# A change to a kernel

A Trainium2 kernel in raw Bass. Each change is traced through the code before it is run; then its result is given, and at the end why.

## The inputs

From the reference program:

~~~python
kernel_name = 'mk_gnn_resnorm_d4_gnn_r8_2c1adf'
~~~

The reference program's inputs, by name, type and shape:

~~~text
x: float32 [6250, 128]
src: int32 [106250]
dst: int32 [106250]
edge_attr_128: float32 [106250, 128]
edge_type_4: int32 [106250]
edge_weight: float32 [106250]
L0_gnn_u: float32 [64, 128]
L0_gnn_W1a: float32 [256, 256]
L0_gnn_b1a: float32 [256]
L0_gnn_W1b: float32 [256, 128]
L0_gnn_b1b: float32 [128]
L0_gnn_W2a: float32 [384, 256]
L0_gnn_b2a: float32 [256]
L0_gnn_W2b: float32 [256, 128]
L0_gnn_b2b: float32 [128]
L1_gnn_W: float32 [128, 128]
L1_gnn_b: float32 [128]
L1_gnn_Wr: float32 [128, 128]
L1_gnn_br: float32 [128]
L1_gnn_gamma: float32 [128]
L1_gnn_beta: float32 [128]
L2_gnn_W: float32 [128, 128]
L2_gnn_b: float32 [128]
L3_gnn_W1: float32 [4, 128, 128]
L3_gnn_root1: float32 [128, 128]
L3_gnn_b1: float32 [128]
L3_gnn_W2: float32 [4, 128, 128]
L3_gnn_root2: float32 [128, 128]
L3_gnn_b2: float32 [128]
~~~

## The kernel

This version passes the check below. Parts that the changes do not touch are left out, as marked.

~~~python
from contextlib import ExitStack
import numpy as np
import concourse.bass as bass
from concourse import mybir
P = 128
N = 6250
E = 106250
F = 128
HID = 256
RELS = 4
U = 4
SLOTS = 4
GE = U * P
ITERS = -(-E // (GE * SLOTS))
GROUPS = ITERS * SLOTS
TILES = GROUPS * U
# ... lines 17 to 22 stand in the diff
NP = CHUNKS * CH
NT = NP // P
SUB = CH // 2
ACC = NP + WIN
PRIME_SLOT = SLOTS
PRIME_BANK = 2
PRIME_PAIR = 4
EPS = 1e-5
F32 = mybir.dt.float32
BF16 = mybir.dt.bfloat16
I32 = mybir.dt.int32
U32 = mybir.dt.uint32
ALU = mybir.AluOpType
ACT = mybir.ActivationFunctionType
AX_X = mybir.AxisListType.X
def gnn(nc, x_rows, x_cols, src, dst, first, etype, eweight, ea_cols, u0, W1a, b1a, W1b, b1b, W2a, b2a, W2b, b2b,
        gW, gb, gWr, gbr, gamma, beta, mW, mb, rW1, rroot1, rb1, rW2, rroot2, rb2, out):
    with ExitStack() as ctx:
        def sb(name, shape, dt=F32):
            return ctx.enter_context(nc.sbuf_tensor(name, shape, dt))
        def sem(name):
            return ctx.enter_context(nc.semaphore(name))
        def sems(name, n):
            return [sem(f"{name}{i}") for i in range(n)]
        tables = [nc.dram_tensor("table_pre", [NP, HID], F32).ap(),
                  nc.dram_tensor("table_gcn", [NP, F], F32).ap(),
                  nc.dram_tensor("table_mean", [NP, F], F32).ap(),
                  nc.dram_tensor("table_rel1", [NP * RELS, F], F32).ap(),
                  nc.dram_tensor("table_rel2", [NP * RELS, F], F32).ap()]
        acc = sb("acc", [P, 3, ACC])
        rest = acc[:, 1, 0:NP]
        X = sb("X", [P, NT, F])
        srci = sb("srci", [P, TILES + SLOTS * U], I32)
        reli = sb("reli", [P, TILES + SLOTS * U], I32)
        dstf = sb("dstf", [P, TILES])
        local = sb("local", [P, TILES])
        src_lo = sb("src_lo", [P, TILES])
        src_hi = sb("src_hi", [P, TILES])
# ... lines 61 to 67 stand in the diff
        iota_b = sb("iota_b", [P, P], BF16)
        ones_b = sb("ones_b", [P, P], BF16)
        zeros_b = sb("zeros_b", [P, P], BF16)
        w1a = sb("w1a", [P, 2, HID])
        w1b = sb("w1b", [P, 2, F])
        w2a = sb("w2a", [P, 3, HID])
        w2b = sb("w2b", [P, 2, F])
        w_gcn = sb("w_gcn", [P, F])
        w_res = sb("w_res", [P, F])
        w_mean = sb("w_mean", [P, F])
        w_rel = [sb("w_rel1", [P, RELS, F]), sb("w_rel2", [P, RELS, F])]
        w_root = [sb("w_root1", [P, F]), sb("w_root2", [P, F])]
        bias = sb("bias", [P, 16])
        B1B, B2A0, B2A1, GB, GBR, GAMMA, BETA, MB, RB1, RB2, U0 = range(11)
        b1a_row = sb("b1a_row", [P, HID])
        b2b_row = sb("b2b_row", [P, F])
        c2 = sb("c2", [P, 2])
        stat = sb("stat", [P, 32])
        MINL, MAXL, SLOW, FAST, STEP, WOFF, EPSC, NMEAN, SSQ, VAR, RSTD, SCALE, SHIFT, WMIN, WMAX, WNEG, RNDS, STDB, WMAXP, WNEGP = range(20)
        roundsi = sb("roundsi", [1, 1], I32)
        dsc = sb("dsc", [P, NT])
        dtmp = sb("dtmp", [P, NT])
        bn = sb("bn", [P, 2, CT, 6])
# ... lines 91 to 95 left out
        def view(at, *shape):
            size = int(np.prod(shape))
            names = "abc"[:len(shape)]
            return work[:, at:at + size].rearrange(
                f"p ({' '.join(names)}) -> p {' '.join(names)}", **dict(zip(names, shape)))
        gat = view(0, SLOTS, U, HID)
        hid = view(4096, SLOTS, U * HID)
        ea = view(8192, SLOTS, GE)
# ... lines 104 to 112 left out
        pre_rows = view(4096, 2, CT, HID)
# ... lines 114 to 119 left out
        staging_a = work[:, 0:TILES].bitcast(I32)
        staging_b = work[:, 1024:1024 + TILES].bitcast(I32)
        staging_c = work[:, 2048:2048 + GROUPS].bitcast(I32)
        staging_d = work[:, 3072:3072 + TILES].bitcast(I32)
        staging_e = work[:, 10240:10240 + TILES]
        bank = [ctx.enter_context(nc.psum_tensor(f"bank{i}", [P, 512], F32)) for i in range(8)]
        HIST = 6
        s_idx, s_param, s_weight = sem("s_idx"), sem("s_param"), sem("s_weight")
        s_const, s_ident, s_prep, s_vote, s_all = sem("s_const"), sem("s_ident"), sem("s_prep"), sem("s_vote"), sem("s_all")
# ... lines 129 to 131 left out
        gathered = [sems(f"gathered{p}_", SLOTS) for p in range(5)]
        hot_ready, seg_done, accumulated = sems("hot_ready", 5), sems("seg_done", 5), sems("accumulated", 5)
# ... lines 134 to 137 left out
        ea_ready = sems("ea_ready", SLOTS)
        pre_done, pre_added, relu_done = sem("pre_done"), sem("pre_added"), sem("relu_done")
        block = ctx.enter_context(nc.Block())
        def chunks(eng, body):
            body(0, 0, False)
            body(1, 1, False)
            with eng.Fori(1, CHUNKS // 2 - 1) as it:
                body(it * 2, 0, False)
                body(it * 2 + 1, 1, False)
# ... lines 147 to 150 left out
        def cols(k, sub=None):
            return bass.ds(k * CH, CH) if sub is None else bass.ds(k * CH + sub * SUB, SUB)
        def node_rows(table, k):
            return table.rearrange("(t p) c -> p t c", p=P)[:, bass.ds(k * CT, CT), :]
# ... lines 155 to 165 left out
        def start_act_loads(act):
            act.dma_start(staging_a, dst).then_inc(s_idx, 16)
            act.dma_start(staging_c, first.partition_broadcast(P)).then_inc(s_idx, 16)
# ... lines 169 to 174 left out
            act.dma_start(bias[:, B2A1:B2A1 + 1], b2a[F:HID].rearrange("(f o) -> f o", o=1)).then_inc(s_param, 16)
# ... lines 176 to 188 left out
        def start_pe(pe):
            pe.wait_ge(s_weight, 32)
            def body(k, s, last):
                pe.wait_ge(xT0_ready[s], (k - s) * 8 + 16)
                if later(k, 1):
                    pe.wait_ge(y_added, k * 3)
                for t in range(CT):
                    mm = pe.matmul(bank[t // 2][:, t % 2 * HID:(t % 2 + 1) * HID], xT0[:, s, t * P:(t + 1) * P],
                                   w1a[:, 0, :], start=True, stop=True)
                mm.then_inc(y_done, 1)
            chunks(pe, body)
        def start_dve_rows(dve):
            dve.wait_ge(s_weight, 32)
            def body(k, s, last):
                for b in range(3):
                    n = 2 if b < 2 else 1
                    dve.wait_ge(y_done, k + 1)
                    if later(k, 2):
                        dve.wait_ge(table_stored[0][s], (k - s) * 8)
                    dve.tensor_tensor(pre_rows[:, s, 2 * b:2 * b + n, :],
                                      bank[b][:, 0:n * HID].rearrange("p (t h) -> p t h", t=n),
                                      b1a_row[:, :].unsqueeze(1).broadcast_to([P, n, HID]), ALU.add).then_inc(y_added, 1)
            chunks(dve, body)
        def start_act_store(act):
            def body(k, s, last):
# ... lines 214 to 219 stand in the diff
            pool.memset(ones_b[:, :], 1.0).then_inc(s_const, 1)
# ... lines 221 to 226 stand in the diff
            pool.wait_ge(s_vote, 3)
            RMAX = bass.bass_isa.ReduceOp.max
            pool.partition_all_reduce(stat[:, SLOW:SLOW + 1], stat[:, MAXL:MAXL + 1], P, RMAX).then_inc(s_all, 1)
            pool.partition_all_reduce(stat[:, WMAX:WMAX + 1], stat[:, WMAXP:WMAXP + 1], P, RMAX).then_inc(s_all, 1)
            pool.partition_all_reduce(stat[:, WNEG:WNEG + 1], stat[:, WNEGP:WNEGP + 1], P, RMAX).then_inc(s_all, 1)
        def start_dve(dve):
            n = [0]
            def done(ins):
# ... lines 235 to 241 stand in the diff
            done(dve.tensor_copy(dstf[:, :], staging_a))
            done(dve.tensor_copy(firstf[:, :], staging_c))
            done(dve.tensor_tensor(local[:, :].rearrange("p (g u) -> p g u", u=U),
                                   dstf[:, :].rearrange("p (g u) -> p g u", u=U),
                                   firstf[:, :].unsqueeze(2).broadcast_to([P, GROUPS, U]), ALU.subtract))
            done(dve.tensor_reduce(stat[:, MINL:MINL + 1], local[:, :], AX_X, ALU.min))
            done(dve.tensor_reduce(stat[:, MAXL:MAXL + 1], local[:, :], AX_X, ALU.max))
            done(dve.tensor_scalar(stat[:, MINL:MINL + 1], stat[:, MINL:MINL + 1], -1.0, None, ALU.mult))
            done(dve.tensor_scalar(stat[:, MAXL:MAXL + 1], stat[:, MAXL:MAXL + 1], 1.0 - WIN, stat[:, MINL:MINL + 1],
                                   ALU.add, ALU.max))
            done(dve.tensor_reduce(stat[:, WMAXP:WMAXP + 1], staging_e, AX_X, ALU.max))
            done(dve.tensor_reduce(stat[:, WMIN:WMIN + 1], staging_e, AX_X, ALU.min))
            done(dve.tensor_scalar(stat[:, WNEGP:WNEGP + 1], stat[:, WMIN:WMIN + 1], -1.0, None, ALU.mult))
            dve.sem_inc(s_vote, 3)
            done(dve.tensor_scalar(reli[:, 0:TILES], srci[:, 0:TILES], 7, None, ALU.logical_shift_right))
            done(dve.tensor_copy(src_hi[:, :], reli[:, 0:TILES]))
            done(dve.tensor_scalar(staging_d, srci[:, 0:TILES], P - 1, None, ALU.bitwise_and))
            done(dve.tensor_copy(src_lo[:, :], staging_d))
            done(dve.scalar_tensor_tensor(reli[:, 0:TILES], srci[:, 0:TILES], float(RELS), staging_b, ALU.mult, ALU.add))
            done(dve.tensor_copy(reli[:, TILES:], reli[:, 0:SLOTS * U]))
            dve.wait_ge(s_all, 3)
            done(dve.tensor_scalar(stat[:, SLOW:SLOW + 1], stat[:, SLOW:SLOW + 1], 0.0, None, ALU.is_gt))
# ... lines 264 to 271 left out
        def load_rounds(eng):
            eng.wait_ge(s_rounds, 1)
            return eng.value_load(roundsi[0:1, 0:1], min_val=1, max_val=WINDOWS)
        def groups(eng, rounds, body, each_round=None):
            with eng.Fori(0, rounds) as r:
                if each_round:
                    each_round(r)
                with eng.Fori(0, ITERS) as it:
                    m = r * ITERS + it
                    body(it, m, m * SLOTS)
        def idx_of(p):
            return reli if p >= 3 else srci
        def pass_act_first(act, p, rounds):
            if p:
                act.wait_ge(idx_ready[p - 1], rounds * GROUPS + SLOTS)
# ... lines 287 to 292 left out
        def next_idx(act, p, it, m, q):
            act.wait_ge(gathered[p][q], (m + 1) * 16 * U)
            act.sem_inc(gate, 1)
            act.copy(slot_idx[:, q, :], idx_of(p)[:, bass.ds((it * SLOTS + SLOTS + q) * U, U)]).then_inc(idx_ready[p], 1)
        def pass_pool(pool, p, rounds):
            width = HID if p == 0 else F
            for s in table_stored[p]:
                pool.wait_ge(s, STORED)
                pool.sem_inc(gate, 1)
            def body(it, m, n):
                for q in range(SLOTS):
                    pool.wait_ge(idx_ready[p], n + q + 1)
                    pool.sem_inc(gate, 1)
                    if p == 0:
                        pool.wait_ge(relu_done, (n + q) * 2 + 2)
                    else:
                        pool.wait_ge(seg_done[p], n + q + 1)
                    pool.sem_inc(gate, 1)
                    for u in range(U):
                        pool.indirect_dma_start(
                            gat[:, q, u, 0:width], None, tables[p],
                            bass.IndirectOffsetOnAxis(ap=slot_idx[:, q, u:u + 1].bitcast(U32), axis=0),
                        ).then_inc(gathered[p][q], 16)
            groups(pool, rounds, body)
        def round_setup(dve, p, r):
            s = setup_step[p]
            dve.wait_ge(s, r * 4 + 1)
            dve.tensor_scalar(base[:, :], firstf[:, :], stat[:, FAST:FAST + 1], stat[:, WOFF:WOFF + 1],
                              ALU.mult, ALU.add).then_inc(s, 1)
            dve.wait_ge(s, r * 4 + 2)
# ... lines 323 to 334 stand in the diff
            ins = dve.tensor_tensor(hot[:, q, :].rearrange("p (u w) -> p u w", u=U),
                                    iota[:, 0:WIN].unsqueeze(1).broadcast_to([P, U, WIN]),
                                    mine.unsqueeze(2).broadcast_to([P, U, WIN]), ALU.is_equal)
            if p == 0:
                dve.tensor_tensor(hot_hi[:, q, :, :], iota[:, 0:NT].unsqueeze(1).broadcast_to([P, U, NT]),
                                  src_hi[:, bass.ds((it * SLOTS + q) * U, U)].unsqueeze(2).broadcast_to([P, U, NT]),
                                  ALU.is_equal)
                for u in range(U):
                    ins = dve.tensor_scalar(hot_lo[:, q, u, :], iota_b[:, :],
                                            src_lo[:, bass.ds((it * SLOTS + q) * U + u, 1)], None, ALU.is_equal)
            ins.then_inc(hot_ready[p], 1)
        def weighted_hot(dve, p, it, n, q):
            dve.wait_ge(seg_done[p], n + q + 1)
            for u in range(U):
                t = (it * SLOTS + q) * U + u
                ins = dve.tensor_scalar(hot[:, q, u * WIN:(u + 1) * WIN], iota[:, 0:WIN], local[:, bass.ds(t, 1)],
                                        ew[:, bass.ds(t, 1)], ALU.is_equal, ALU.mult)
            ins.then_inc(hot_ready[p], 1)
# ... lines 353 to 360 stand in the diff
            dve.sem_inc(accumulated[p], PRIME_BANK)
            dve.memset(stat[:, WOFF:WOFF + 1], 0.0).then_inc(setup_step[p], 1)
            if p == 0:
# ... lines 364 to 396 stand in the diff
            dve.wait_ge(accumulated[p], rounds * GROUPS + PRIME_BANK)
            dve.sem_inc(pass_done[p], 1)
        def segment_sum(pe, p, n, q):
            pe.wait_ge(hot_ready[p], n + q + 1)
            pe.wait_ge(accumulated[p], n + q + 1)
            into = bank[4 + q % 2]
            if p:
                for u in range(U):
                    mm = pe.matmul(into[:, 0:WIN], gat[:, q, u, 0:F], hot[:, q, u * WIN:(u + 1) * WIN],
                                   start=(u == 0), stop=(u == U - 1))
            else:
                for c in range(2):
                    for u in range(U):
                        pe.matmul(into[:, c * WIN:(c + 1) * WIN], hid[:, q, u * HID + c * F:u * HID + (c + 1) * F],
                                  hot[:, q, u * WIN:(u + 1) * WIN], start=(u == 0), stop=(u == U - 1))
                upper = hot[:, q, :].bitcast(BF16).rearrange("p (u w t) -> p u w t", u=U, t=2)
                for u in range(U):
                    pe.matmul(into[:, 2 * WIN:3 * WIN], ones_b[:, :], upper[:, u, :, 1], start=(u == 0), stop=(u == U - 1))
                for u in range(U):
                    mm = pe.matmul(bank[HIST][:, 0:NT], hot_lo[:, q, u, :], hot_hi[:, q, u, :], start=False, stop=False,
                                   skip_group_check=True)
            mm.then_inc(seg_done[p], 1)
        def pass_pe(pe, p, rounds):
# ... lines 420 to 450 stand in the diff
            act.preload_act_table(ACT.Relu)
            def body(it, m, n):
                for q in range(SLOTS):
                    for h in range(2):
                        act.wait_ge(pre_added, (n + q) * 2 + h + 1 + PRIME_PAIR)
                        act.wait_ge(seg_done[0], n + q + 1)
                        act.activation(hid[:, q, h * 2 * HID:(h + 1) * 2 * HID],
                                       gat[:, q, 2 * h:2 * h + 2, :].rearrange("p u c -> p (u c)"),
                                       ACT.Relu).then_inc(relu_done, 1)
                    next_idx(act, 0, it, m, q)
            groups(act, rounds, body)
        def pass_act(act, p, rounds):
            def body(it, m, n):
                for q in range(SLOTS):
                    next_idx(act, p, it, m, q)
            groups(act, rounds, body)
        def pass0_sp(sp, rounds):
            def body(it, m, n):
                for q in range(SLOTS):
                    sp.wait_ge(pre_done, (n + q) * 2 + 2)
                    sp.sem_inc(gate, 1)
                    sp.dma_start(ea[:, q, :], ea_cols[:, bass.ds((it * SLOTS + q) * GE, GE)]).then_inc(ea_ready[q], 16)
            groups(sp, rounds, body)
        def norm_stats(dve, step, k, s):
            for j in range(CT):
                ins = dve.bn_stats(bn[:, s, j, :], tsum[:, s, j, :])
            ins.then_inc(step, 1)
            dve.wait_ge(step, k * 4 + 1)
# ... lines 479 to 481 left out
            ins.then_inc(step, 1)
        def norm_root(act, step, root, k, s):
            act.wait_ge(step, k * 4 + 2)
            act.activation(std[:, s * CT:(s + 1) * CT], mv[:, s * CT:(s + 1) * CT, 1], ACT.Sqrt,
                           bias=stat[:, EPSC:EPSC + 1]).then_inc(root, 1)
        def norm_apply(dve, step, root, k, s, to):
            dve.wait_ge(root, k + 1)
            dve.reciprocal(rstd[:, s * CT:(s + 1) * CT], std[:, s * CT:(s + 1) * CT]).then_inc(step, 1)
            dve.wait_ge(step, k * 4 + 3)
# ... lines 491 to 493 left out
            ins.then_inc(step, 1)
        def x_row(k):
            return lambda j: X[:, bass.ds(k * CT + j, 1), :].rearrange("p o f -> p (o f)")
        def two_banks(a, b):
            return ((0, 3, bank[a][:, 0:3 * F]), (3, 2, bank[b][:, 0:2 * F]))
        def turn(pe, tile_of, a, b):
            for t0, n, into in two_banks(a, b):
                for j in range(n):
                    mm = pe.transpose(into[:, j * P:(j + 1) * P], tile_of(t0 + j), ident[:, :])
            return mm
        def xT_tile(s):
            return lambda t: xT[:, s, t * P:(t + 1) * P]
        def add_x(dve, k, s, a, b, done):
            for t0, n, b_ in two_banks(a, b):
                dve.tensor_tensor(tsum[:, s, t0:t0 + n, :], b_.rearrange("p (t f) -> p t f", f=F),
                                  X[:, bass.ds(k * CT + t0, n), :], ALU.add).then_inc(done, 1)
# ... lines 510 to 513 left out
        (n0_mean, n0_agg, n0_aggT, n0_hid, n0_relu, n0_out, n0_step, n0_root, n0_pre, n0_bias, n0_rows, n0_c2, n0_deg,
         n0_sum) = (sem(f"n0_{x}") for x in ("mean", "agg", "aggT", "hid", "relu", "out", "step", "root", "pre", "bias", "rows",
# ... lines 516 to 533 left out
        def node0_pe(pe):
# ... lines 535 to 537 left out
            for c in range(2):
                mm = pe.matmul(bank[7][:, c:c + 1], w2a[:, 2, c * F:(c + 1) * F], bias[:, U0:U0 + 1], start=True, stop=True)
            mm.then_inc(n0_c2, 1)
            def agg(k, s):
# ... lines 542 to 544 left out
                for sub in range(2):
                    for c in range(2):
                        mm = pe.matmul(bank[sub][:, 0:SUB], w1b[:, c, :],
                                       mean[:, s, c * CH + sub * SUB:c * CH + (sub + 1) * SUB], start=(c == 0), stop=(c == 1))
                mm.then_inc(n0_agg, 1)
            def body(k, s, last):
# ... lines 551 to 553 left out
                for c in range(2):
                    for sub in range(2):
                        pe.matmul(bank[2 + 2 * c + sub][:, 0:SUB], w2a[:, 0, c * F:(c + 1) * F],
                                  xT[:, s, sub * SUB:(sub + 1) * SUB], start=True, stop=False)
                pe.wait_ge(n0_aggT, k * 2 + 2)
                for c in range(2):
                    for sub in range(2):
                        mm = pe.matmul(bank[2 + 2 * c + sub][:, 0:SUB], w2a[:, 1, c * F:(c + 1) * F],
                                       aggT[:, s, sub * SUB:(sub + 1) * SUB], start=False, stop=True)
                mm.then_inc(n0_hid, 1)
# ... lines 564 to 570 left out
                for t0, n, into in two_banks(6, 7):
                    for j in range(n):
                        for c in range(2):
                            at = c * CH + (t0 + j) * P
                            mm = pe.matmul(into[:, j * F:(j + 1) * F], h2T[:, s, at:at + P], w2b[:, c, :],
                                           start=(c == 0), stop=(c == 1))
                mm.then_inc(n0_out, 1)
            agg(0, 0)
            chunks(pe, body)
        def node0_act(act):
# ... lines 581 to 584 left out
            def body(k, s, last):
                act.wait_ge(n0_hid, k + 1)
                for c in range(2):
                    for sub in range(2):
                        act.activation(h2T[:, s, c * CH + sub * SUB:c * CH + (sub + 1) * SUB],
                                       bank[2 + 2 * c + sub][:, 0:SUB], ACT.Relu, bias=c2[:, c:c + 1]).then_inc(n0_relu, 1)
                norm_root(act, n0_step, n0_root, k, s)
                act.wait_ge(n0_step, k * 4 + 4)
                if later(k, 2):
                    act.wait_ge(table_stored[1][s], (k - s) * 8)
                act.sem_inc(gate, 1)
                for j in range(CT):
                    ins = act.activation(rows[:, s, j, :], x_row(k)(j), ACT.Copy, scale=dsc[:, bass.ds(k * CT + j, 1)])
                ins.then_inc(n0_rows, 1)
            chunks(act, body)
        def node0_dve(dve):
            dve.wait_ge(s_param, PARAMS)
            dve.wait_ge(n0_c2, 1)
            dve.tensor_tensor(c2[:, :], bank[7][:, 0:2], bias[:, B2A0:B2A1 + 1], ALU.add)
            dve.tensor_scalar(dsc[:, :], bank[HIST][:, 0:NT], 1.0, None, ALU.max).then_inc(n0_deg, 1)
# ... lines 605 to 620 left out
            def body(k, s, last):
                dve.wait_ge(n0_agg, k + 1)
                if later(k, 2):
                    dve.wait_ge(n0_hid, k - 1)
                for sub in range(2):
                    half = slice(sub * SUB, (sub + 1) * SUB)
                    dve.scalar_tensor_tensor(aggT[:, s, half], ratio[:, s, half], bias[:, B1B:B1B + 1], bank[sub][:, 0:SUB],
                                             ALU.mult, ALU.add).then_inc(n0_aggT, 1)
                if not last:
                    means(k + 1, 1 - s)
                dve.wait_ge(n0_out, k + 1)
                add_x(dve, k, s, 6, 7, n0_sum)
                dve.wait_ge(n0_sum, k * 2 + 2)
                dve.tensor_tensor(tsum[:, s, :, :], tsum[:, s, :, :], b2b_row[:, :].unsqueeze(1).broadcast_to([P, CT, F]),
                                  ALU.add).then_inc(n0_bias, 1)
                dve.wait_ge(n0_bias, k + 1)
                norm_stats(dve, n0_step, k, s)
                norm_apply(dve, n0_step, n0_root, k, s, x_row(k))
            means(0, 0)
            chunks(dve, body)
        r1_row, r1_turn, r1_xT, r1_mm, r1_relu = (sem(f"r1_{x}") for x in ("row", "turn", "xT", "mm", "relu"))
        def side1_pe(pe):
            def body(k, s, last):
                pe.wait_ge(r1_row, k + 1)
                if later(k, 1):
                    pe.wait_ge(r1_xT, k * 2)
                turn(pe, lambda t: rows[:, s, t, :], 0, 1).then_inc(r1_turn, 1)
                pe.wait_ge(r1_xT, k * 2 + 2)
                if later(k, 1):
                    pe.wait_ge(r1_relu, k * 2)
                for sub in range(2):
                    mm = pe.matmul(bank[2 + sub][:, 0:SUB], w_res[:, :], xT[:, s, sub * SUB:(sub + 1) * SUB], start=True, stop=True)
                mm.then_inc(r1_mm, 1)
            chunks(pe, body)
        def side1_act(act):
# ... lines 656 to 659 left out
            def body(k, s, last):
                if later(k, 2):
                    act.wait_ge(r1_turn, k - 1)
                    act.sem_inc(gate, 1)
                act.activation(rows[:, s, :, :], X[:, bass.ds(k * CT, CT), :], ACT.Copy).then_inc(r1_row, 1)
                act.wait_ge(r1_turn, k + 1)
                if later(k, 2):
                    act.wait_ge(r1_mm, k - 1)
                for t0, n, b in two_banks(0, 1):
                    act.activation(xT[:, s, t0 * P:(t0 + n) * P], b, ACT.Copy).then_inc(r1_xT, 1)
                act.wait_ge(r1_mm, k + 1)
                act.sem_inc(gate, 1)
                for sub in range(2):
                    act.activation(rest[:, cols(k, sub)], bank[2 + sub][:, 0:SUB], ACT.Relu,
                                   bias=bias[:, GBR:GBR + 1]).then_inc(r1_relu, 1)
            chunks(act, body)
        (n1_rs, n1_mean, n1_mm, n1_relu, n1_y, n1_bn, n1_c, n1_u, n1_turn, n1_sum, n1_step, n1_root, n1_one) = (
            sem(f"n1_{x}") for x in ("rs", "mean", "mm", "relu", "y", "bn", "c", "u", "turn", "sum", "step", "root", "one"))
        def node1_pool(pool):
            clear_sums(pool, 1, n1_mean)
        def node1_act(act):
            act.wait_ge(pass_done[1], 1)
            act.preload_act_table(ACT.Sqrt)
            def body(k, s, last):
                if later(k, 2):
                    act.wait_ge(n1_mean, k - 1)
                    act.sem_inc(gate, 1)
                act.activation(rdeg[:, s, :], acc[:, 2, cols(k)], ACT.Sqrt).then_inc(n1_rs, 1)
                if later(k, 1):
                    after(k - 1, 1 - s)
                if last:
                    after(k, s)
            def after(k, s):
# ... lines 693 to 695 left out
                for sub in range(2):
                    ins = act.activation(aggT[:, s, sub * SUB:(sub + 1) * SUB], bank[2 * s + sub][:, 0:SUB], ACT.Relu,
# ... lines 698 to 708 left out
        def node1_pe(pe):
            pe.wait_ge(pass_done[1], 1)
            def body(k, s, last):
                pe.wait_ge(n1_mean, k + 1)
                if later(k, 2):
                    pe.wait_ge(n1_relu, k - 1)
                for sub in range(2):
                    mm = pe.matmul(bank[2 * s + sub][:, 0:SUB], w_gcn[:, :], mean[:, s, sub * SUB:(sub + 1) * SUB],
                                   start=True, stop=True)
                mm.then_inc(n1_mm, 1)
# ... lines 719 to 731 left out
            def body(k, s, last):
                if not last:
                    scaled(k + 1, 1 - s)
                dve.wait_ge(n1_relu, k + 1)
                dve.tensor_tensor(rest[:, cols(k)], rest[:, cols(k)], aggT[:, s, :], ALU.add).then_inc(n1_y, 1)
# ... lines 737 to 768 left out
        def node1_sp(sp):
            def store(k, s, last):
                sp.wait_ge(n1_step, k * 4 + 4)
                sp.sem_inc(gate, 1)
                sp.dma_start(node_rows(tables[2], k), X[:, bass.ds(k * CT, CT), :]).then_inc(table_stored[2][s], 16)
            chunks(sp, store)
        BY_ACT, BY_DVE = (0, 2), (1, 3, 4)
        class Rel:
            def __init__(self, name):
                self.xT, self.root_mm, self.root, self.mm, self.by_act, self.by_dve = (
                    sem(f"{name}_{x}") for x in ("xT", "root_mm", "root", "mm", "by_act", "by_dve"))
        rel1, rel2 = Rel("rel1"), Rel("rel2")
        def rel_pe(pe, i, rel, k, s, parts):
            pe.wait_ge(rel.xT, k * parts + parts)
            for sub in range(2):
                mm = pe.matmul(bank[sub][:, 0:SUB], w_root[i][:, :], xT[:, s, sub * SUB:(sub + 1) * SUB], start=True, stop=True)
            mm.then_inc(rel.root_mm, 1)
            for t in range(CT):
# ... lines 787 to 791 left out
                pe.matmul(bank[3 + t][:, :], xT[:, s, t * P:(t + 1) * P], w_rel[i][:, :, :].rearrange("p r f -> p (r f)"),
                          start=True, stop=True).then_inc(rel.mm, 1)
        def rel_act(act, p, i, rel, k, s):
            act.wait_ge(rel.root_mm, k + 1)
            act.sem_inc(gate, 1)
            for sub in range(2):
                act.activation(rest[:, cols(k, sub)], bank[sub][:, 0:SUB], ACT.Identity,
# ... lines 799 to 801 left out
            for t in BY_ACT:
                act.wait_ge(rel.mm, k * CT + t + 1)
                act.activation(rel_rows[:, s, t, :], bank[3 + t][:, :], ACT.Copy).then_inc(rel.by_act, 1)
        def rel_dve(dve, p, rel, k, s):
# ... lines 806 to 808 left out
            for t in BY_DVE:
                dve.wait_ge(rel.mm, k * CT + t + 1)
                dve.tensor_copy(rel_rows[:, s, t, :], bank[3 + t][:, :]).then_inc(rel.by_dve, 1)
# ... lines 812 to 820 left out
        (n2_mean, n2_mm, n2_min, n2_relu, n2_exp, n2_u, n2_turn, n2_sum, n2_bn, n2_mv, n2_std, n2_row, n2_turn2, n2_kept) = (
            sem(f"n2_{x}") for x in ("mean", "mm", "min", "relu", "exp", "u", "turn", "sum", "bn", "mv", "std", "row", "turn2",
                                     "kept"))
        def node2_pe(pe):
            pe.wait_ge(pass_done[2], 1)
            def product(k, s):
# ... lines 827 to 830 left out
                for sub in range(2):
                    mm = pe.matmul(bank[2 * s + sub][:, 0:SUB], w_mean[:, :], mean[:, s, sub * SUB:(sub + 1) * SUB],
                                   start=True, stop=True)
                mm.then_inc(n2_mm, 1)
            def body(k, s, last):
                if not last:
                    product(k + 1, 1 - s)
                pe.wait_ge(n2_u, k + 1)
                if later(k, 2):
                    pe.wait_ge(n2_sum, k * 2 - 2)
                turn(pe, xT_tile(s), 4 + 2 * s, 5 + 2 * s).then_inc(n2_turn, 1)
# ... lines 842 to 852 left out
        def node2_act(act):
            act.wait_ge(pass_done[2], 1)
            act.preload_act_table(ACT.Exp)
            def body(k, s, last):
                act.wait_ge(n2_min, k * 2 + 2)
                if later(k, 2):
                    act.wait_ge(n2_u, k - 1)
                for sub in range(2):
                    ins = act.activation(aggT[:, s, sub * SUB:(sub + 1) * SUB], bank[2 * s + sub][:, 0:SUB], ACT.Relu,
                                         bias=bias[:, MB:MB + 1])
                ins.then_inc(n2_relu, 1)
                act.activation(h2T[:, s, CH:2 * CH], h2T[:, s, 0:CH], ACT.Exp).then_inc(n2_exp, 1)
# ... lines 865 to 867 left out
            def relations(k, s, last):
                act.wait_ge(n2_turn2, k + 1)
                if later(k, 2):
                    act.wait_ge(rel1.mm, (k - 1) * CT)
# ... lines 872 to 875 left out
        def node2_dve(dve):
# ... lines 877 to 880 left out
            def tail(k, s):
                dve.wait_ge(n2_turn, k + 1)
                for t0, n, b in two_banks(4 + 2 * s, 5 + 2 * s):
                    x_ = X[:, bass.ds(k * CT + t0, n), :]
# ... lines 885 to 896 left out
                dve.tensor_scalar(mv[:, bass.ds(k * CT, CT), :], mv_slot[:, s, :, :], 1.0, None, ALU.mult).then_inc(n2_mv, 1)
            def body(k, s, last):
                dve.wait_ge(n2_mm, k + 1)
                if later(k, 2):
                    dve.wait_ge(n2_exp, k - 1)
                for sub in range(2):
                    dve.tensor_scalar(h2T[:, s, sub * SUB:(sub + 1) * SUB], bank[2 * s + sub][:, 0:SUB], bias[:, MB:MB + 1], 0.0,
                                      ALU.add, ALU.min).then_inc(n2_min, 1)
                if not last:
                    means(k + 1, 1 - s)
                dve.wait_ge(n2_exp, k + 1)
                if later(k, 2):
                    dve.wait_ge(n2_turn, k - 1)
                dve.scalar_tensor_tensor(xT[:, s, :], h2T[:, s, CH:2 * CH], -1.0, aggT[:, s, :], ALU.add,
                                         ALU.add).then_inc(n2_u, 1)
                if later(k, 1):
                    tail(k - 1, 1 - s)
                if last:
                    tail(k, s)
# ... lines 916 to 920 left out
            def applied(k, s):
# ... lines 922 to 925 left out
                for j in range(CT):
                    t = bass.ds(k * CT + j, 1)
# ... lines 928 to 936 left out
        def node2_pool(pool):
            clear_sums(pool, 2, n2_mean)
            def keep(k, s, last):
                pool.wait_ge(n2_row, k + 1)
                pool.sem_inc(gate, 1)
                pool.tensor_copy(X[:, bass.ds(k * CT, CT), :], rows[:, s, :, :]).then_inc(n2_kept, 1)
# ... lines 943 to 949 left out
            def body(k, s, last):
                if not last:
                    summed(k + 1, 1 - s)
                rel_dve(dve, 4, rel2, k, s)
            summed(0, 0)
            chunks(dve, body)
        def node3_act(act):
            act.wait_ge(pass_done[3], 1)
            def body(k, s, last):
                act.wait_ge(n3_sum, k + 1)
                if later(k, 2):
                    act.wait_ge(rel2.mm, (k - 1) * CT)
                act.activation(xT[:, s, :], h2T[:, s, 0:CH], ACT.Relu).then_inc(rel2.xT, 1)
                rel_act(act, 4, 1, rel2, k, s)
# ... lines 964 to 966 left out
            def body(k, s, last):
                if later(k, 1):
                    pe.wait_ge(rel2.root, k * 2)
                rel_pe(pe, 1, rel2, k, s, 1)
# ... lines 971 to 973 left out
        n4_u, n4_turn, n4_sum, n4_step, n4_root = (sem(f"n4_{x}") for x in ("u", "turn", "sum", "step", "root"))
# ... lines 975 to 980 left out
            def body(k, s, last):
                if not last:
                    summed(k + 1, 1 - s)
                dve.wait_ge(n4_turn, k + 1)
                add_x(dve, k, s, 2 * s, 2 * s + 1, n4_sum)
                dve.wait_ge(n4_sum, k * 2 + 2)
                norm_stats(dve, n4_step, k, s)
                if later(k, 2):
                    dve.wait_ge(out_stored[s], (k - s) * 8)
                    dve.sem_inc(gate, 1)
                norm_apply(dve, n4_step, n4_root, k, s, lambda j: rows[:, s, j, :])
# ... lines 992 to 994 left out
            def body(k, s, last):
                pe.wait_ge(n4_u, k + 1)
                if later(k, 2):
                    pe.wait_ge(n4_sum, k * 2 - 2)
                turn(pe, xT_tile(s), 2 * s, 2 * s + 1).then_inc(n4_turn, 1)
# ... lines 1000 to 1002 left out
            def body(k, s, last):
                norm_root(act, n4_step, n4_root, k, s)
# ... lines 1005 to 1086 left out
def kernel(x, src, dst, edge_attr_128, edge_type_4, edge_weight, **w):
# ... lines 1088 to 1091 left out
    x = np.pad(np.asarray(x), ((0, NP - N), (0, 0)))
# ... lines 1093 to 1095 left out
    arrays = {
# ... lines 1097 to 1100 left out
        "first": dst_pad[::GE],
# ... lines 1102 to 1116 left out
    out = nc.dram_tensor("out", (NP, F), F32, kind="ExternalOutput").ap()
# ... lines 1118 to 1120 left out
~~~

## The check

Each version is built for the chip and then run in the instruction-level simulator with its race detector on. The run must end, and the outputs must be finite and agree with the reference within bounds. A version can fail by a data race, a semaphore race, a deadlock, NaN or inf, wrong values, a read of memory that it has not written, or a refusal by the build. The simulator fills memory that was never written with NaN and refuses most reads of bytes that still belong to an earlier tile.

## Change 1, to the kernel above

~~~diff
--- before.py
+++ after.py
@@ -17,6 +17,7 @@
 EP = TILES * P
 WIN = 64
 WINDOWS = -(-N // WIN)
+LAG = 2
 CT = 5
 CH = CT * P
 CHUNKS = -(-N // (2 * CH)) * 2
@@ -61,7 +62,7 @@
         ew = sb("ew", [P, TILES])
         firstf = sb("firstf", [P, GROUPS])
         base = sb("base", [P, GROUPS])
-        basei = sb("basei", [1, GROUPS], I32)
+        basei = sb("basei", [1, GROUPS + SLOTS], I32)
         slot_idx = sb("slot_idx", [P, SLOTS, U], I32)
         ident = sb("ident", [P, P])
         iota = sb("iota", [P, P])
@@ -214,6 +215,7 @@
                 act.wait_ge(y_added, k * 3 + 3)
                 act.dma_start(node_rows(tables[0], k), pre_rows[:, s, :, :]).then_inc(table_stored[0][s], 16)
             chunks(act, body)
+        CONSTANTS = 7
         def start_pool(pool):
             pool.iota(staging_d[:, 0:P], pattern=[[1, P]], base=0, channel_multiplier=0).then_inc(s_const, 1)
             pool.memset(ident[:, :], 0.0).then_inc(s_const, 1)
@@ -221,6 +223,7 @@
             pool.memset(zeros_b[:, :], 0.0).then_inc(s_const, 1)
             pool.memset(acc[:, :, :], 0.0).then_inc(s_const, 1)
             pool.memset(stat[:, EPSC:EPSC + 1], EPS).then_inc(s_const, 1)
+            pool.memset(basei[:, :], 0).then_inc(s_const, 1)
             pool.wait_ge(s_const, 2)
             pool.affine_select(out=ident[:, :], in_=ident[:, :], compare_op=ALU.not_equal, fill=1.0, base=0,
                                pattern=[[-1, P]], channel_multiplier=1).then_inc(s_ident, 1)
@@ -235,7 +238,7 @@
                 n[0] += 1
                 ins.then_inc(s_prep, 1)
                 dve.wait_ge(s_prep, n[0])
-            dve.wait_ge(s_const, 6)
+            dve.wait_ge(s_const, CONSTANTS)
             done(dve.tensor_copy(iota[:, :], staging_d[:, 0:P]))
             done(dve.tensor_copy(iota_b[:, :], staging_d[:, 0:P]))
             dve.wait_ge(s_idx, 80)
@@ -323,12 +326,13 @@
             dve.tensor_tensor(local[:, :].rearrange("p (g u) -> p g u", u=U),
                               dstf[:, :].rearrange("p (g u) -> p g u", u=U),
                               base[:, :].unsqueeze(2).broadcast_to([P, GROUPS, U]), ALU.subtract).then_inc(s, 1)
-            dve.tensor_copy(basei[:, :], base[0:1, :]).then_inc(s, 1)
+            dve.tensor_copy(basei[:, LAG:LAG + GROUPS], base[0:1, :]).then_inc(s, 1)
             dve.wait_ge(s, r * 4 + 4)
             dve.tensor_tensor(stat[:, WOFF:WOFF + 1], stat[:, WOFF:WOFF + 1], stat[:, STEP:STEP + 1],
                               ALU.add).then_inc(s, 1)
         def load_bases(dve, it):
-            return [dve.value_load(basei[0:1, bass.ds(it * SLOTS + q, 1)], min_val=0, max_val=NP) for q in range(SLOTS)]
+            return nc.values_load_multi_w_load_instructions(
+                basei[0:1, bass.ds(it * SLOTS, SLOTS)], engines=[mybir.EngineType.DVE], min_val=0, max_val=NP)[1]
         def one_hot(dve, p, it, n, q):
             dve.wait_ge(seg_done[p], n + q + 1)
             mine = local[:, bass.ds((it * SLOTS + q) * U, U)]
@@ -353,8 +357,8 @@
         def accumulate(dve, p, at, n, q):
             planes = 3 if p == 0 else 1
             there = acc[:, 0:planes, bass.ds(at, WIN)]
-            dve.wait_ge(seg_done[p], n + q + 1 + PRIME_SLOT)
-            dve.wait_ge(accumulated[p], n + q + PRIME_BANK)
+            dve.wait_ge(seg_done[p], n + (q + 1 + PRIME_SLOT))
+            dve.wait_ge(accumulated[p], n + (q + PRIME_BANK))
             dve.tensor_tensor(there, there, bank[4 + q % 2][:, 0:planes * WIN].rearrange("p (c w) -> p c w", c=planes),
                               ALU.add).then_inc(accumulated[p], 1)
         def pass_dve(dve, p, rounds):
@@ -364,33 +368,31 @@
                 dve.sem_inc(pre_added, PRIME_PAIR)
             else:
                 dve.wait_ge(acc_zero[p], 1)
-            def body(it, m, n):
+            step = weighted_hot if p >= 3 else one_hot
+            def body(r, it, first=False):
+                m = r * ITERS + it
+                n = m * SLOTS
                 at = load_bases(dve, it)
-                if p == 0:
-                    for q in range(SLOTS):
-                        one_hot(dve, p, it, n, q)
+                for q in range(SLOTS):
+                    step(dve, p, it, n, q)
+                    if not first or q >= LAG:
+                        accumulate(dve, p, at[q], n, q - LAG)
+                    if p == 0:
                         for h in range(2):
                             g = gat[:, q, 2 * h:2 * h + 2, :].rearrange("p u c -> p (u c)")
                             dve.wait_ge(gathered[p][q], (m + 1) * 16 * U)
                             dve.wait_ge(pre_done, (n + q) * 2 + h + 1 + 2 * SLOTS)
                             dve.tensor_tensor(g, g, bank[q % 2 * 2 + h][:, :], ALU.add).then_inc(pre_added, 1)
-                        if q:
-                            accumulate(dve, p, at[q - 1], n, q - 1)
-                    accumulate(dve, p, at[SLOTS - 1], n, SLOTS - 1)
-                else:
-                    for q in range(SLOTS):
-                        (weighted_hot if p >= 3 else one_hot)(dve, p, it, n, q)
-                    for q in range(SLOTS):
-                        accumulate(dve, p, at[q], n, q)
-            def setup(r):
+            with dve.Fori(0, rounds) as r:
                 round_setup(dve, p, r)
                 dve.wait_ge(setup_step[p], r * 4 + 5)
                 dve.sem_inc(gate, 1)
-            with dve.Fori(0, rounds) as r:
-                setup(r)
-                with dve.Fori(0, ITERS) as it:
-                    m = r * ITERS + it
-                    body(it, m, m * SLOTS)
+                body(r, 0, True)
+                with dve.Fori(1, ITERS) as it:
+                    body(r, it)
+                at = load_bases(dve, ITERS)
+                for q in range(LAG):
+                    accumulate(dve, p, at[q], (r + 1) * GROUPS, q - LAG)
                 if p == 0:
                     dve.wait_ge(hot_ready[0], (r + 1) * GROUPS)
                     dve.tensor_scalar(src_lo[:, :], src_lo[:, :], 0.0, -1.0, ALU.mult, ALU.add)
@@ -420,31 +422,39 @@
             pe.sem_inc(seg_done[p], PRIME_SLOT)
             if p == 0:
                 pe.sem_inc(pre_done, 2 * SLOTS)
-                pe.wait_ge(s_const, 6)
+                pe.wait_ge(s_const, CONSTANTS)
                 pe.matmul(bank[HIST][:, 0:NT], zeros_b[:, :], zeros_b[:, 0:NT], start=True, stop=False, skip_group_check=True)
             def pre(m, n, q):
-                pe.wait_ge(ea_ready[q], (m + 1) * 16)
+                slot = q % SLOTS
+                pe.wait_ge(ea_ready[slot], (m + q // SLOTS + 1) * 16)
                 for h in range(2):
                     pe.wait_ge(pre_added, (n + q) * 2 + h + 1)
                     for j in range(2):
                         u = 2 * h + j
-                        mm = pe.matmul(bank[q % 2 * 2 + h][:, j * HID:(j + 1) * HID], ea[:, q, u * P:(u + 1) * P],
+                        mm = pe.matmul(bank[q % 2 * 2 + h][:, j * HID:(j + 1) * HID], ea[:, slot, u * P:(u + 1) * P],
                                        w1a[:, 1, :], start=True, stop=True)
                     mm.then_inc(pre_done, 1)
+            def body0(r, it, last=False):
+                m = r * ITERS + it
+                n = m * SLOTS
+                for q in range(SLOTS):
+                    pe.wait_ge(relu_done, (n + q) * 2 + 2 + 2 * SLOTS)
+                    segment_sum(pe, p, n, q)
+                    if not last or q + LAG < SLOTS:
+                        pre(m, n, q + LAG)
             def body(it, m, n):
-                if p == 0:
-                    for q in range(SLOTS):
-                        pre(m, n, q)
-                        if q:
-                            pe.wait_ge(relu_done, (n + q - 1) * 2 + 2 + 2 * SLOTS)
-                            segment_sum(pe, p, n, q - 1)
-                    pe.wait_ge(relu_done, (n + SLOTS - 1) * 2 + 2 + 2 * SLOTS)
-                    segment_sum(pe, p, n, SLOTS - 1)
-                else:
-                    for q in range(SLOTS):
-                        pe.wait_ge(gathered[p][q], (m + 1) * 16 * U)
-                        segment_sum(pe, p, n, q)
-            groups(pe, rounds, body)
+                for q in range(SLOTS):
+                    pe.wait_ge(gathered[p][q], (m + 1) * 16 * U)
+                    segment_sum(pe, p, n, q)
+            if p:
+                groups(pe, rounds, body)
+            else:
+                with pe.Fori(0, rounds) as r:
+                    for q in range(LAG):
+                        pre(r * ITERS, r * GROUPS, q)
+                    with pe.Fori(0, ITERS - 1) as it:
+                        body0(r, it)
+                    body0(r, ITERS - 1, True)
         def pass0_act(act, rounds):
             act.sem_inc(relu_done, 2 * SLOTS)
             pass_act_first(act, 0, rounds)
~~~

### Trace

1. Hunks in order.
- `LAG = 2` added.
- `basei` grows to `[1, GROUPS + SLOTS]` I32.
- `CONSTANTS = 7`; Pool adds `memset(basei)` on `s_const`; the DVE wait on `s_const` goes from 6 to 7.
- `round_setup` copies `base` into `basei[:, LAG:LAG + GROUPS]`.
- `load_bases` becomes one multi-value load of 4 entries.
- `accumulate`: only the brackets change in the `seg_done` and `accumulated` waits.
- `pass_dve`: `accumulate` lags by 2 groups, trip 0 is peeled, a tail of 2 is added; touches `hot`, `acc`, banks 4/5, `gat`, banks 0-3.
- `pass_pe`: the `s_const` wait becomes 7; `pre` runs 2 groups ahead of `segment_sum`, with a prologue and a peeled last trip.

2. Sizes. GE = 512, ITERS = ceil(106250/2048) = 52, GROUPS = 208. `basei` has 212 entries, 16 bytes more than before. A group is numbered g = n+q, with slot g%4. The primes are `seg_done` 4, `accumulated` 2, `pre_added` 4, `pre_done` 8, `relu_done` 8.

3. `s_const`. Pool makes 7 increments: iota and six memsets. Both consumers wait for 7, the total, so the value means all are complete. The `basei` memset is one partition on GpSimd into SBUF, which is legal. DVE passes `wait_ge(s_const, CONSTANTS)` in `start_dve` before `round_setup` overwrites entries 2..209, so memset and copy are ordered. Pool's own `wait_ge(s_const, 2)` sits on the same engine and the new memset comes after both increments it counts.

4. `basei` indices. Entry 2+j holds the base of group j. Trip `it` loads 4it..4it+3, so `at[q]` is the base of group 4it+q-2, and `accumulate` is called with q-2: they match. Trip 0 loads 0..3, where 0 and 1 are memset zeros and unused because `first` skips q<2. The tail loads 208..211: in range, 208 and 209 are groups 206 and 207, 210 and 211 are zeros. Is the copy complete before the load? `dve.wait_ge(s, r * 4 + 4)` and `wait_ge(setup_step[p], r * 4 + 5)` precede `body(r, 0, True)`. The loads of the earlier round precede the next copy in the sequencer's order.

5. `accumulate` with negative q. For group g' = n+q-2 the waits are `seg_done` ≥ g'+5 and `accumulated` ≥ g'+2. At q=-2, `n + (q + PRIME_BANK)` is n+0; at q=-1, n+1. The bank is `4 + q % 2`: -2%2 = 0 and -1%2 = 1 in Python, and n is a multiple of 4, so the parity equals that of g'. Trip 0: groups 0, 1; trip 1: 2..5; trip 51: 202..205; tail with n = 208: 206, 207. That is 208 per round, agreeing with `rounds * GROUPS + PRIME_BANK`.

6. Banks 4/5. `segment_sum(g)` waits `accumulated` ≥ g+1. With prime 2 that means g-1 accumulates are complete, groups 0..g-2, and g-2 is the last reader of the same bank. `accumulate(g)` waits for g+5, i.e. g+1 segment sums. Consecutive accumulates into overlapping `acc` windows are chained by `accumulated` ≥ g+2.

7. Liveness for p>0. DVE runs step(g), acc(g-2), step(g+1). step(g) needs `seg_done` ≥ g+1, so sum g-4; acc(g-2) needs sum g-2, which needs hot(g-2), acc(g-4) and the gather, all earlier. The gather of g needs `seg_done` ≥ g+1 and `idx_ready`, neither changed. Sum 207 needs acc(205), issued in trip 51 before the tail.

8. PE order for p=0: pre0, pre1, seg0, pre2, seg1, pre3, ..., seg205, pre207, seg206, seg207. In the last trip `q + LAG < SLOTS` keeps q=0,1, giving pre206 after seg204 and pre207 after seg205. There are 208 pre calls in order, 2 increments each, so add(g,h)'s wait `2g+h+1+8` still names pre(g,h).

9. `ea_ready`. For q+2 = 4, 5 the slot is 0, 1 and the wait is (m+2)·16, the load for trip m+1. SP issues group g once `pre_done` ≥ 2g+2, that is 2g-6 real increments, pre through g-4, the previous reader of that slot. One DMA is in flight per slot semaphore. The prologue of round r waits (52r+1)·16, matching SP's count.

10. Banks 0-3. pre(g,h) waits `pre_added` ≥ 2g+h+1, i.e. 2(g-2)+h+1 real adds, so add(g-2,h), the last reader of bank `q % 2 * 2 + h`, is done. With q up to 5 the parity still equals that of g.

11. Could the new interleave form a cycle? DVE runs hot(g), acc(g-2), add(g). acc(g-2) needs seg(g-2), which needs relu(g-2) (`2g'+2+8`), hence add(g-2), and acc(g-4); on PE it follows pre(g-1), which needs add(g-3). All come earlier on DVE. add(g) needs pre(g), placed after seg(g-2) and needing add(g-2), and gather(g), which needs relu(g-4) and the index copied after relu(g-4). relu(g) needs seg(g-4). Start: hot0, add0 (pre0 passes on the prime), hot1, add1, hot2, acc0 (seg0 needs relu0, hot0, `accumulated` ≥ 1), add2 (pre2 follows seg0). End: hot207, acc205, add207 (pre207 follows seg205), then seg206, seg207 and the tail. Every wait points backward.

12. Slot reuse for p=0. `hot`, `hot_hi`, `hot_lo` slot q are rewritten after `seg_done` ≥ g+1, so seg(g-4) has read them. `hid` has the same guard on ACT. The add on `gat` waits `gathered[p][q]` ≥ (m+1)·64 as written. The removed PE block carried the `relu_done` waits, which reappear in `body0`; the removed DVE block carried no wait of its own beyond those kept.

13. Round boundary. `round_setup` rewrites `local` after the tail accumulates; these wait for seg207, which waited on `hot_ready` from the last reader of `local` or, in pass 0, from a later DVE instruction. The next round's pre208 needs add206, done. `src_lo` is rewritten after `hot_ready[0]` ≥ 208.

14. Build matters. `body(r, 0, True)` and `load_bases(dve, ITERS)` hand integers to `bass.ds`, as `chunks` bodies do with k = 0, 1. DVE now loads 4 values at three sites per pass over 5 passes, and PE gains two wait sites per round. The Trainium skill does not say what register budget applies or what `values_load_multi_w_load_instructions` returns; the printed lines show no illegal operand.

15. Weighing. Counts, banks and indices close in steps 3 to 13, and no cycle appears. The riskiest new access is the tail load of `basei` 208..211, closed by the 212-entry size and `pool.memset(basei[:, :], 0)` under the wait for 7. The remaining risk is a build refusal over registers or the new load call, which the printed lines do not show. The forecast is a pass.

Verdict before the run: it passes the check (chance of passing: 72 in 100).

### Result

The version passed the check.

## Why change 1 passed

A near version read memory that it had not written, or went out of bounds:

~~~text
RuntimeError: Attempt to read data for sbuf tensor basei (id: 17) accessed memory that's partially uninitialized
~~~

From that version to this one:

~~~diff
--- before.py
+++ after.py
@@ -216,4 +216,5 @@
                 act.dma_start(node_rows(tables[0], k), pre_rows[:, s, :, :]).then_inc(table_stored[0][s], 16)
             chunks(act, body)
+        CONSTANTS = 7
         def start_pool(pool):
             pool.iota(staging_d[:, 0:P], pattern=[[1, P]], base=0, channel_multiplier=0).then_inc(s_const, 1)
@@ -223,4 +224,5 @@
             pool.memset(acc[:, :, :], 0.0).then_inc(s_const, 1)
             pool.memset(stat[:, EPSC:EPSC + 1], EPS).then_inc(s_const, 1)
+            pool.memset(basei[:, :], 0).then_inc(s_const, 1)
             pool.wait_ge(s_const, 2)
             pool.affine_select(out=ident[:, :], in_=ident[:, :], compare_op=ALU.not_equal, fill=1.0, base=0,
@@ -237,5 +239,5 @@
                 ins.then_inc(s_prep, 1)
                 dve.wait_ge(s_prep, n[0])
-            dve.wait_ge(s_const, 6)
+            dve.wait_ge(s_const, CONSTANTS)
             done(dve.tensor_copy(iota[:, :], staging_d[:, 0:P]))
             done(dve.tensor_copy(iota_b[:, :], staging_d[:, 0:P]))
@@ -421,5 +423,5 @@
             if p == 0:
                 pe.sem_inc(pre_done, 2 * SLOTS)
-                pe.wait_ge(s_const, 6)
+                pe.wait_ge(s_const, CONSTANTS)
                 pe.matmul(bank[HIST][:, 0:NT], zeros_b[:, :], zeros_b[:, 0:NT], start=True, stop=False, skip_group_check=True)
             def pre(m, n, q):
~~~

The change shifts the group bases by `LAG`: `round_setup` now writes only `basei[:, LAG:LAG + GROUPS]`, entries 2..209 of a 212-entry row. `load_bases` reads all four entries `bass.ds(it * SLOTS, SLOTS)` in one load, whether or not `accumulate` uses them. The peeled trip reads 0..3 and the tail, `load_bases(dve, ITERS)`, reads 208..211. Entries 0, 1, 210 and 211 are read but never written by the copy.

`pool.memset(basei[:, :], 0).then_inc(s_const, 1)` writes them. It is the seventh increment of `s_const`, and `dve.wait_ge(s_const, CONSTANTS)` with 7, the full count, holds VectorE until the memset is complete, ahead of both the copy and the loads.

The near version lacks the memset and waits for 6. Its message names `basei` as partially uninitialized, which fits a four-entry load with two unwritten entries. The message gives no index; likely it is the first trip's load of 0..3. The rule here, that the load of `basei` must cover written bytes only, comes from the message.

In the starting kernel the row had `GROUPS` entries and `tensor_copy(basei[:, :], base[0:1, :])` filled it whole.

The four extra values feed no `accumulate`. Their effect unwritten on a chip, against `max_val=NP`, is not run.

The trace in hindsight. Steps 3 and 4 decided it: they found entries 0, 1, 210 and 211 outside the copy and covered them with the memset under the wait for 7.

Step 15 ranked the tail load 208..211 as riskiest; the load of 0..3 carries the same risk and comes first.

Step 3 holds in "the new memset comes after both increments it counts": all seven increments come from Pool, whose queue is strict FIFO by the PSUM page of the Trainium skill, and the `iota` and the `ident` memset are issued first.

Step 14 is false in "PE gains two wait sites per round": the prologue adds 6 waits to the code of pass 0 and the peeled last trip 18. It left the register budget and the new load call open; the result shows the build accepts both. Steps 7 and 11 rested on left-out lines for the priming of `idx_ready` in `pass_act_first`; the simulator run ended.

To carry over. When a buffer is padded for a lagged pipeline and a wide load reads whole groups of entries, list what the first and tail trips read against what the copy writes. Unused entries still need a writer, and the reader must be ordered behind that write, here by a wait that counts its increment.
